# A change to a kernel

A Trainium2 kernel in Tile for eight cores. Each change is traced through the code before it is run; then its result is given, and at the end why.

## The inputs

From the reference program:

~~~python
kernel_name = 'mk_sandwich_d1_jaxref_r4_ddaa05'
_drawn_inputs = setup_float32
def setup_float32(seed: int=0):
    np.random.seed(seed)
    _w = jnp.asarray
    def _L0_attn_setup():
        import jax, jax.numpy as jnp
        import numpy as np
        import math
        D_MODEL = 512
        N_HEADS = 16
        D_HEAD = 128
        BATCH = 2
        SEQ = 512
        key = jax.random.key(0)
        ks = jax.random.split(key, 5)
        std = 0.02
        x = jax.random.normal(ks[0], (BATCH, SEQ, D_MODEL), dtype=jnp.float32)
        W_Q = std * jax.random.normal(ks[1], (N_HEADS, D_HEAD, D_MODEL), dtype=jnp.float32)
        W_K = std * jax.random.normal(ks[2], (N_HEADS, D_HEAD, D_MODEL), dtype=jnp.float32)
        W_V = std * jax.random.normal(ks[3], (N_HEADS, D_HEAD, D_MODEL), dtype=jnp.float32)
        W_O = std * jax.random.normal(ks[4], (N_HEADS, D_MODEL, D_HEAD), dtype=jnp.float32)
        return {'x': x, 'W_Q': W_Q, 'W_K': W_K, 'W_V': W_V, 'W_O': W_O}
    _L0_attn_in = _L0_attn_setup()
    def _L0_ffn_setup():
        import jax, jax.numpy as jnp
        import numpy as np
        D_MODEL = 512
        HIDDEN = int(2 * D_MODEL * 4 / 3)
        def ternary_quant(w):
            s = jnp.mean(jnp.abs(w))
            q = jnp.clip(jnp.round(w / s), -1.0, 1.0) * s
            return w + jax.lax.stop_gradient(q - w)
        key = jax.random.key(0)
        k0, k1, k2, k3 = jax.random.split(key, 4)
        x = jax.random.normal(k0, (4, 1024, D_MODEL), dtype=jnp.float32)
        std_in = 1.0 / np.sqrt(D_MODEL)
        std_h = 1.0 / np.sqrt(HIDDEN)
        w1 = jax.random.uniform(k1, (HIDDEN, D_MODEL), jnp.float32, -std_in, std_in)
        w3 = jax.random.uniform(k2, (HIDDEN, D_MODEL), jnp.float32, -std_in, std_in)
        w2 = jax.random.uniform(k3, (D_MODEL, HIDDEN), jnp.float32, -std_h, std_h)
        return {'x': x, 'w1': w1, 'w3': w3, 'w2': w2}
    _L0_ffn_in = _L0_ffn_setup()
    _d = {'L0_attn_x': _L0_attn_in['x'], 'L0_attn_W_Q': _L0_attn_in['W_Q'], 'L0_attn_W_K': _L0_attn_in['W_K'], 'L0_attn_W_V': _L0_attn_in['W_V'], 'L0_attn_W_O': _L0_attn_in['W_O'], 'L0_ffn_w1': _L0_ffn_in['w1'], 'L0_ffn_w3': _L0_ffn_in['w3'], 'L0_ffn_w2': _L0_ffn_in['w2']}
    _x0 = _d['L0_attn_x']
    _d['L0_attn_x'] = jax.random.normal(jax.random.fold_in(jax.random.key(0), 1), (2, 1024, 512), dtype=_x0.dtype)
    del _x0
    return _d
def setup_float32(seed=0):
    import zlib
    import numpy as np
    out = dict(_drawn_inputs(seed))
    spreads = {}
    factors = {}
    for name, (base, spread) in spreads.items():
        noise = np.random.default_rng([zlib.crc32(name.encode()), seed]).standard_normal(out[name].shape)
        drawn = base * np.exp(spread * noise) if base else spread * noise
        out[name] = jnp.asarray(drawn.astype(out[name].dtype))
    for name, factor in factors.items():
        out[name] = (out[name] * factor).astype(out[name].dtype)
    return out
def setup_inputs():
    return {k: jnp.asarray(v).astype(jnp.bfloat16) for k, v in setup_float32(0).items()}
~~~

## The kernel

This version passes the check below.

~~~python
import math
import ml_dtypes
import numpy as np
from concourse import bass, mybir
F32 = mybir.dt.float32
BF16 = mybir.dt.bfloat16
ALU = mybir.AluOpType
ACTF = mybir.ActivationFunctionType
AX = mybir.AxisListType
D = 512
S = 1024
HID = 1365
HPC = 4
GROUPS = [list(range(8))]
EPS = 1e-5
NCH = 11
CHUNKS = ((0, 512), (512, 256), (768, 256))
def input_shard_spec():
    heads = (("core_b", "hbm"), None, None)
    return {
        "L0_attn_W_Q": heads,
        "L0_attn_W_K": heads,
        "L0_attn_W_V": heads,
        "L0_attn_W_O": heads,
    }
def kernel(tc, ins, outs):
    nc = tc.nc
    out = outs[0]
    x_rows = ins["L0_attn_x"][:, :, :].flatten_outer_dims()
    wq, wk, wv, wo = (ins["L0_attn_W_" + n] for n in "QKVO")
    w1, w3, w2 = ins["L0_ffn_w1"], ins["L0_ffn_w3"], ins["L0_ffn_w2"]
    scale = 1.0 / math.sqrt(128)
    cst = np.zeros((128, 288), np.float32)
    cst[:, 0:128] = np.eye(128)
    for p in range(128):
        cst[p, 128 + (p // 64) * 16 + p % 16] = 1.0
    cst[:, 160:288] = np.triu(np.ones((128, 128)))
    ctable = nc.inline_tensor(cst.astype(ml_dtypes.bfloat16))
    mtab = np.ones((8, 48), np.float32)
    mtab[7, : 1360 - 1317] = 0.0
    mtable = nc.inline_tensor(mtab)
    with (
        tc.tile_pool(name="const", bufs=1) as cp,
        tc.tile_pool(name="work", bufs=2) as wp,
        tc.tile_pool(name="xnp", bufs=4) as xp,
        tc.tile_pool(name="small", bufs=8) as sp,
        tc.tile_pool(name="ps_s", bufs=3, space=bass.MemoryType.PSUM) as ps_s,
        tc.tile_pool(name="ps_z", bufs=2, space=bass.MemoryType.PSUM) as ps_z,
        tc.tile_pool(name="ps_m", bufs=3, space=bass.MemoryType.PSUM) as ps_m,
    ):
        cc_t = cp.tile([128, 288], BF16, name="cc_t")
        nc.sync.dma_start(out=cc_t[:], in_=ctable[:, :])
        ident = cc_t[:, 0:128]
        sel = cc_t[:, 128:160]
        tri = cc_t[:, 160:288]
        nat = {}
        def load_w(n, w, eng):
            tl = wp.tile([128, HPC, D], BF16, name="wnat")
            eng.dma_start(out=tl[:], in_=w[:, :, :].rearrange("h e d -> e h d"))
            nat[n] = tl
        load_w("q", wq, nc.sync)
        pid = nc.partition_id(engines=[mybir.EngineType.SP, mybir.EngineType.Activation])
        base = nc.snap((pid // 4) * 1024)
        xt = []
        for t in range(8):
            xx = cp.tile([128, D], BF16, name=f"x{t}")
            eng = nc.scalar if t % 2 == 0 else nc.sync
            eng.dma_start(out=xx[:], in_=x_rows[bass.ds(base + t * 128, 128), :])
            xt.append(xx)
        load_w("k", wk, nc.sync)
        load_w("v", wv, nc.sync)
        offA = nc.snap(pid * 176)
        offB = nc.s_assert_within(nc.snap(pid * 176 + 128 - (pid // 7) * 43), 0, HID - 48)
        nA = cp.tile([128, 2, D], BF16, name="nA")
        nB = cp.tile([48, 2, D], BF16, name="nB")
        for m, w in ((0, w1), (1, w3)):
            nc.sync.dma_start(out=nA[:, m], in_=w[bass.ds(offA, 128), :])
            nc.sync.dma_start(out=nB[:, m], in_=w[bass.ds(offB, 48), :])
        n2 = cp.tile([128, 4, 176], BF16, name="n2")
        with nc.allow_non_contiguous_dma("w2 column slices"):
            nc.sync.dma_start(out=n2[:, :, 0:128], in_=w2[:, bass.ds(offA, 128)].rearrange("(k p) r -> p k r", p=128))
            nc.sync.dma_start(out=n2[:, :, 128:176], in_=w2[:, bass.ds(offB, 48)].rearrange("(k p) r -> p k r", p=128))
            maskp = cp.tile([48, 1], F32, name="maskp")
            nc.sync.dma_start(out=maskp[:], in_=mtable[bass.ds(pid, 1), :].rearrange("o p -> p o"))
            maskf = cp.tile([128, 48], F32, name="maskf")
            nc.sync.dma_start(out=maskf[:], in_=mtable[bass.ds(pid, 1), :].to_broadcast([128, 48]))
        wonat = cp.tile([128, HPC, 4, 128], BF16, name="wonat")
        for h in range(HPC):
            nc.sync.dma_start(out=wonat[:, h], in_=wo[h, :, :].rearrange("(k p) e -> p k e", p=128))
        xo = []
        for c, (s0, w) in enumerate(CHUNKS):
            J = w // 128
            t_ = cp.tile([32 * J, D], BF16, name=f"xo{c}")
            for j in range(J):
                for b in range(2):
                    q = j * 32 + b * 16
                    nc.sync.dma_start(out=t_[q:q + 16, :],
                                      in_=x_rows[bass.ds(pid * 16 + (b * 1024 + s0 + j * 128), 16), :])
            xo.append(t_)
        ones32 = cp.tile([128, 128], F32, name="ones32")
        nc.vector.memset(ones32[:], 1.0)
        mhalf = cp.tile([128, 1], F32, name="mhalf")
        nc.vector.memset(mhalf[:], -0.5)
        eps_t = cp.tile([128, 1], F32, name="eps_t")
        nc.vector.memset(eps_t[:], EPS)
        def copy(i, o, a):
            if i % 2 == 0:
                nc.vector.tensor_copy(out=o, in_=a)
            else:
                nc.scalar.copy(out=o, in_=a)
        def stats(src, n=128):
            st = sp.tile([n, 6], F32, name="st")
            nc.vector.bn_stats(out=st[:], in_=src)
            mv = sp.tile([n, 2], F32, name="mv")
            nc.vector.bn_aggr(out=mv[:], in_=st[:])
            return mv
        def ln_stats(src, eps, n):
            mv = stats(src, n)
            rstd = sp.tile([n, 1], F32, name="rstd")
            nc.gpsimd.tensor_scalar(out=rstd[:], in0=mv[:, 1:2], scalar1=eps, scalar2=None, op0=ALU.add)
            nc.gpsimd.tensor_tensor(out=rstd[:], in0=rstd[:], in1=mhalf[0:n, :], op=ALU.pow)
            return mv, rstd
        xnT = cp.tile([128, 4, S], BF16, name="xnT")
        wT = {n: cp.tile([128, 4, D], BF16, name=f"w{n}T") for n in "qkv"}
        def weight_T(n):
            for k in range(4):
                pt = ps_m.tile([128, 4, 128], BF16, name="pm")
                for h in range(HPC):
                    nc.tensor.transpose(pt[:, h], nat[n][:, h, k * 128:(k + 1) * 128], ident)
                copy(k, wT[n][:, k, :], pt[:].rearrange("p h e -> p (h e)"))
        def x_tile(t):
            mv = stats(xt[t][:])
            std = sp.tile([128, 1], F32, name="std")
            nc.scalar.activation(out=std[:], in_=mv[:, 1:2], func=ACTF.Sqrt, bias=eps_t[:])
            rstd = sp.tile([128, 1], F32, name="rstd0")
            nc.vector.reciprocal(out=rstd[:], in_=std[:])
            xn = xp.tile([128, D], BF16, name="xn")
            nc.vector.tensor_scalar(out=xn[:], in0=xt[t][:], scalar1=mv[:, 0:1], scalar2=rstd[:],
                                    op0=ALU.subtract, op1=ALU.mult)
            pt = ps_m.tile([128, 4, 128], BF16, name="pm")
            for k in range(4):
                nc.tensor.transpose(pt[:, k], xn[:, k * 128:(k + 1) * 128], ident)
            copy(t, xnT[:, :, t * 128:(t + 1) * 128], pt[:])
        weight_T("q")
        for t in range(8):
            x_tile(t)
        weight_T("k")
        weight_T("v")
        qT = cp.tile([128, HPC, S], BF16, name="qT")
        kT = cp.tile([128, HPC, S], BF16, name="kT")
        v_sb = cp.tile([128, 8, HPC, 129], BF16, name="v_sb")
        nc.gpsimd.memset(v_sb[:, :, :, 128:129], 1.0)
        def project_qk(c, who):
            for h in range(HPC):
                for i, (n, dst) in enumerate((("q", qT), ("k", kT))):
                    p = ps_m.tile([128, 512], F32, name="pm")
                    for k in range(4):
                        nc.tensor.matmul(p[:], lhsT=wT[n][:, k, h * 128:(h + 1) * 128],
                                         rhs=xnT[:, k, c * 512:(c + 1) * 512], start=(k == 0), stop=(k == 3))
                    copy(i * who, dst[:, h, c * 512:(c + 1) * 512], p[:])
        def project_v(t, who):
            p = ps_m.tile([128, 4, 128], F32, name="pm")
            for k in range(4):
                nc.tensor.matmul(p[:].rearrange("p h e -> p (h e)"), lhsT=xnT[:, k, t * 128:(t + 1) * 128],
                                 rhs=wT["v"][:, k, :], start=(k == 0), stop=(k == 3))
            copy(who, v_sb[:, t, :, 0:128], p[:])
        woT = cp.tile([128, HPC, D], BF16, name="woT")
        def out_weight_T():
            for h in range(HPC):
                pt = ps_m.tile([128, 4, 128], BF16, name="pm")
                for k in range(4):
                    nc.tensor.transpose(pt[:, k], wonat[:, h, k], ident)
                copy(0, woT[:, h, :], pt[:].rearrange("p k d -> p (k d)"))
        zT = cp.tile([128, HPC, S], BF16, name="zT")
        lbuf = cp.tile([128, 8, HPC], F32, name="lbuf")
        def attend(c):
            s0, w = CHUNKS[c]
            J = w // 128
            mb = s0 // 128
            nm = mb + J
            segs, banks, off = {}, [], 0
            order = list(range(mb)) + [mb + j for j in range(J)]
            if J == 4:
                order = list(range(mb)) + [mb, mb + 1, mb + 3, mb + 2]
            cur, used = [], 0
            for m in order:
                st = max(0, (m - mb) * 128)
                width = w - st
                if used + width > 512:
                    banks.append((cur, off, used))
                    off, cur, used = off + used, [], 0
                cur.append((m, st, used, width))
                segs[m] = (off + used, st)
                used += width
            banks.append((cur, off, used))
            total = off + used
            zn = wp.tile([128, J, HPC, 128], BF16, name="zn")
            for h in range(HPC):
                pT = wp.tile([128, total], BF16, name="pT")
                for cur, off, used in banks:
                    sc = ps_s.tile([128, 512], F32, name="sc")
                    for m, st, o, width in cur:
                        nc.tensor.matmul(sc[:, o:o + width], lhsT=kT[:, h, m * 128:(m + 1) * 128],
                                         rhs=qT[:, h, s0 + st:s0 + w], start=True, stop=True)
                    nc.scalar.activation(out=pT[:, off:off + used], in_=sc[:, 0:used], func=ACTF.Exp, scale=scale)
                    for m, st, o, width in cur:
                        if m >= mb:
                            d = pT[:, off + o:off + o + 128]
                            nc.vector.tensor_tensor(out=d, in0=d, in1=tri, op=ALU.mult)
                for jp in range(J // 2):
                    z = ps_z.tile([128, 2, 129], F32, name="z")
                    for jj in range(2):
                        j = jp * 2 + jj
                        last = mb + j
                        for m in range(last + 1):
                            o, st = segs[m]
                            o += j * 128 - st
                            nc.tensor.matmul(z[:, jj], lhsT=pT[:, o:o + 128], rhs=v_sb[:, m, h, :],
                                             start=(m == 0), stop=(m == last))
                    rl = sp.tile([128, 2], F32, name="rl")
                    nc.vector.reciprocal(out=rl[:], in_=z[:, :, 128])
                    nc.vector.tensor_tensor(out=zn[:, jp * 2:jp * 2 + 2, h], in0=z[:, :, 0:128],
                                            in1=rl[:].unsqueeze(2).to_broadcast([128, 2, 128]), op=ALU.mult)
            for j in range(J):
                pt = ps_m.tile([128, 4, 128], BF16, name="pm")
                for h in range(HPC):
                    nc.tensor.transpose(pt[:, h], zn[:, j, h], ident)
                copy(j, zT[:, :, s0 + j * 128:s0 + (j + 1) * 128], pt[:])
        def exchange(c):
            s0, w = CHUNKS[c]
            J = w // 128
            send = cp.tile([128, J, D], BF16, name=f"send{c}")
            recv = cp.tile([128, J, D], BF16, name=f"recv{c}")
            for j in range(J):
                p = ps_m.tile([128, 512], F32, name="pm")
                for h in range(HPC):
                    nc.tensor.matmul(p[:], lhsT=zT[:, h, s0 + j * 128:s0 + (j + 1) * 128], rhs=woT[:, h, :],
                                     start=(h == 0), stop=(h == HPC - 1))
                copy(j, send[:, j], p[:])
            with tc.collective(replica_groups=GROUPS, shared_outs=[recv[:]], sems=1) as cc:
                inc = cc.remote_dma_broadcast_einops(recv[:], send[:], remote_sem=cc.sems[0],
                                                     rearrange="R (S a) j d -> S (R a) j d")
                cc.wait_inc(cc.sems[0], inc, acquire=[recv[:]])
            return recv
        fw = {}
        def ffn_weights():
            for m in range(2):
                nc.vector.tensor_scalar(out=nB[:, m], in0=nB[:, m], scalar1=maskp[:], scalar2=None, op0=ALU.mult)
            nc.vector.tensor_tensor(out=n2[:, :, 128:176], in0=n2[:, :, 128:176],
                                    in1=maskf[:].unsqueeze(1).to_broadcast([128, 4, 48]), op=ALU.mult)
            asum = cp.tile([128, 4], F32, name="asum")
            asumB = cp.tile([48, 2], F32, name="asumB")
            nc.vector.tensor_reduce(out=asum[:, 0:2], in_=nA[:], axis=AX.X, op=ALU.add, apply_absolute_value=True)
            nc.vector.tensor_reduce(out=asumB[:], in_=nB[:], axis=AX.X, op=ALU.add, apply_absolute_value=True)
            nc.vector.tensor_reduce(out=asum[:, 2:3], in_=n2[:], axis=AX.XY, op=ALU.add, apply_absolute_value=True)
            nc.vector.tensor_tensor(out=asum[0:48, 0:2], in0=asum[0:48, 0:2], in1=asumB[:], op=ALU.add)
            pm = ps_m.tile([1, 3], F32, name="pm")
            nc.tensor.matmul(pm[:], lhsT=ones32[:, 0:1], rhs=asum[:, 0:3], start=True, stop=True)
            tot_mine = cp.tile([1, 4], F32, name="tot_mine")
            nc.vector.memset(tot_mine[:], 0.0)
            nc.vector.tensor_copy(out=tot_mine[:, 0:3], in_=pm[:])
            tot_all = cp.tile([1, 8, 4], F32, name="tot_all")
            with tc.collective(replica_groups=GROUPS, shared_outs=[tot_all[:]], sems=1) as cc:
                inc = cc.remote_dma_broadcast_einops(tot_all[:], tot_mine[:], remote_sem=cc.sems[0], repeat="R p c -> S p R c")
                cc.wait_inc(cc.sems[0], inc, acquire=[tot_all[:]])
            tot = cp.tile([1, 4], F32, name="tot")
            nc.vector.tensor_reduce(out=tot[:], in_=tot_all[:].rearrange("p r c -> p c r"), axis=AX.X, op=ALU.add)
            pm2 = ps_m.tile([128, 4], F32, name="pm")
            nc.tensor.matmul(pm2[:], lhsT=ones32[0:1, :], rhs=tot[:], start=True, stop=True)
            s_all = cp.tile([128, 3], F32, name="s_all")
            nc.vector.tensor_scalar(out=s_all[:], in0=pm2[:, 0:3], scalar1=1.0 / (HID * D), scalar2=None, op0=ALU.mult)
            inv_s = cp.tile([128, 3], F32, name="inv_s")
            nc.vector.reciprocal(out=inv_s[:], in_=s_all[:])
            half_s1 = cp.tile([128, 1], F32, name="half_s1")
            nc.vector.tensor_scalar(out=half_s1[:], in0=s_all[:, 0:1], scalar1=0.5, scalar2=None, op0=ALU.mult)
            epsf = cp.tile([128, 1], F32, name="epsf")
            nc.vector.tensor_tensor(out=epsf[:], in0=inv_s[:, 0:1], in1=inv_s[:, 1:2], op=ALU.mult)
            nc.vector.tensor_tensor(out=epsf[:], in0=epsf[:], in1=inv_s[:, 2:3], op=ALU.mult)
            nc.vector.tensor_tensor(out=epsf[:], in0=epsf[:], in1=epsf[:], op=ALU.mult)
            nc.vector.tensor_scalar(out=epsf[:], in0=epsf[:], scalar1=4.0 * EPS, scalar2=None, op0=ALU.mult)
            def ternarize(ap, sc):
                nc.vector.tensor_scalar(out=ap, in0=ap, scalar1=sc, scalar2=192.0, op0=ALU.mult, op1=ALU.add)
                nc.vector.tensor_scalar(out=ap, in0=ap, scalar1=191.0, scalar2=193.0, op0=ALU.max, op1=ALU.min)
                nc.vector.tensor_scalar(out=ap, in0=ap, scalar1=192.0, scalar2=None, op0=ALU.subtract)
            for m in range(2):
                ternarize(nA[:, m], inv_s[:, m:m + 1])
                ternarize(nB[:, m], inv_s[0:48, m:m + 1])
            ternarize(n2[:], inv_s[:, 2:3])
            w13m = cp.tile([128, 2 * 4 * 176], BF16, name="w13m")
            for m in range(2):
                pt = ps_m.tile([128, 704], BF16, name="pm")
                for k in range(4):
                    nc.tensor.transpose(pt[:, k * 128:(k + 1) * 128], nA[:, m, k * 128:(k + 1) * 128], ident)
                    nc.tensor.transpose(pt[:, 512 + k * 48:560 + k * 48], nB[:, m, k * 128:(k + 1) * 128], ident[0:48, 0:48])
                copy(0, w13m[:, m * 512:(m + 1) * 512], pt[:, 0:512])
                copy(1, w13m[:, 1024 + m * 192:1024 + (m + 1) * 192], pt[:, 512:704])
            w2mA = cp.tile([128, D], BF16, name="w2mA")
            w2mB = cp.tile([48, D], BF16, name="w2mB")
            pt = ps_m.tile([128, 4, 128], BF16, name="pm")
            for k in range(4):
                nc.tensor.transpose(pt[:, k], n2[:, k, 0:128], ident)
            nc.vector.tensor_copy(out=w2mA[:], in_=pt[:].rearrange("p k d -> p (k d)"))
            pt = ps_m.tile([48, 4, 128], BF16, name="pm")
            for k in range(4):
                nc.tensor.transpose(pt[:, k], n2[:, k, 128:176], ident)
            nc.vector.tensor_copy(out=w2mB[:], in_=pt[:].rearrange("p k d -> p (k d)"))
            w13 = cp.tile([128, 8, 1408], BF16, name="w13")
            w2a = cp.tile([128, 8, D], BF16, name="w2a")
            w2b = cp.tile([128, 3, D], BF16, name="w2b")
            with tc.collective(replica_groups=GROUPS, shared_outs=[w13[:], w2a[:], w2b[:]], sems=1) as cc:
                inc = cc.remote_dma_broadcast_einops(w13[:], w13m[:], remote_sem=cc.sems[0], repeat="R p f -> S p R f")
                inc += cc.remote_dma_broadcast_einops(w2a[:], w2mA[:], remote_sem=cc.sems[0],
                                                      repeat="R p d -> S p R d")
                inc += cc.remote_dma_broadcast_einops(w2b[:], w2mB[:], remote_sem=cc.sems[0],
                                                      repeat="R (i j) d -> S (R j) i d", sizes={"i": 3})
                cc.wait_inc(cc.sems[0], inc, acquire=[w13[:], w2a[:], w2b[:]])
            w13B = cp.tile([128, 8, 3, 8, 16], BF16, name="w13B")
            for i in range(3):
                nc.vector.tensor_copy(
                    out=w13B[:, :, i],
                    in_=w13[:, :, 1024:1408].rearrange("p r (m i j) -> p m i r j", m=8, i=3)[:, :, i],
                )
            def w13_chunk(i, m, k):
                if i < 8:
                    o = m * 512 + k * 128
                    return w13[:, i, o:o + 128]
                return w13B[:, m * 4 + k, i - 8].rearrange("p r j -> p (r j)")
            fw.update(chunk=w13_chunk, w2a=w2a, w2b=w2b, half_s1=half_s1, epsf=epsf)
        def ffn(c, recv):
            s0, w = CHUNKS[c]
            J = w // 128
            T = 32 * J
            acc = ps_m.tile([T, 512], F32, name="pm")
            for j in range(J):
                nc.tensor.matmul(acc[j * 32:(j + 1) * 32, :], lhsT=sel, rhs=recv[:, j, :], start=True, stop=True)
            mv, rstd = ln_stats(acc[:], EPS, T)
            x1 = wp.tile([T, D], F32, name="x1")
            nc.vector.tensor_scalar(out=x1[:], in0=acc[:], scalar1=mv[:, 0:1], scalar2=rstd[:],
                                    op0=ALU.subtract, op1=ALU.mult)
            nc.vector.tensor_tensor(out=x1[:], in0=x1[:], in1=xo[c][:], op=ALU.add)
            mv, rstd = ln_stats(x1[:], EPS, T)
            xn2 = wp.tile([T, D], BF16, name="xn2")
            nc.vector.tensor_scalar(out=xn2[:], in0=x1[:], scalar1=mv[:, 0:1], scalar2=rstd[:],
                                    op0=ALU.subtract, op1=ALU.mult)
            pt = ps_m.tile([128, 4, T], BF16, name="pm")
            for k in range(4):
                nc.tensor.transpose(pt[:, k], xn2[:, k * 128:(k + 1) * 128], ident[0:T, 0:T])
            xn2T = wp.tile([128, 4, T], BF16, name="xn2T")
            nc.scalar.copy(out=xn2T[:], in_=pt[:])
            g = wp.tile([128, NCH, T], BF16, name="g")
            G = 512 // T
            for i0 in range(0, NCH, G):
                n = min(G, NCH - i0)
                h1 = ps_m.tile([128, G, T], F32, name="pm")
                h3 = ps_m.tile([128, G, T], F32, name="pm")
                for m, hp in ((0, h1), (1, h3)):
                    for i in range(n):
                        for k in range(4):
                            nc.tensor.matmul(hp[:, i], lhsT=fw["chunk"](i0 + i, m, k),
                                             rhs=xn2T[:, k, :], start=(k == 0), stop=(k == 3))
                th = wp.tile([128, G, T], F32, name="th")
                nc.scalar.activation(out=th[:, 0:n], in_=h1[:, 0:n], func=ACTF.Tanh, scale=fw["half_s1"][:])
                nc.vector.scalar_tensor_tensor(out=th[:, 0:n], in0=th[:, 0:n], scalar=1.0, in1=h1[:, 0:n],
                                               op0=ALU.add, op1=ALU.mult)
                nc.vector.tensor_tensor(out=g[:, i0:i0 + n], in0=th[:, 0:n], in1=h3[:, 0:n], op=ALU.mult)
            y = ps_m.tile([T, 512], F32, name="pm")
            for i in range(NCH):
                rhs = fw["w2a"][:, i, :] if i < 8 else fw["w2b"][:, i - 8, :]
                nc.tensor.matmul(y[:], lhsT=g[:, i], rhs=rhs, start=(i == 0), stop=(i == NCH - 1))
            mv, rstd = ln_stats(y[:], fw["epsf"][0:T, :], T)
            y2 = wp.tile([T, D], F32, name="y2")
            nc.vector.tensor_scalar(out=y2[:], in0=y[:], scalar1=mv[:, 0:1], scalar2=rstd[:],
                                    op0=ALU.subtract, op1=ALU.mult)
            fin = cp.tile([T, D], BF16, name=f"fin{c}")
            nc.vector.tensor_tensor(out=fin[:], in0=y2[:], in1=x1[:], op=ALU.add)
            every = wp.tile([T, 8, D], BF16, name="every")
            with tc.collective(replica_groups=GROUPS, shared_outs=[every[:]], sems=1) as cc:
                inc = cc.remote_dma_broadcast_einops(every[:], fin[:], remote_sem=cc.sems[0], repeat="R p f -> S p R f")
                cc.wait_inc(cc.sems[0], inc, acquire=[every[:]])
            for j in range(J):
                for b in range(2):
                    o = s0 + j * 128
                    q = j * 32 + b * 16
                    eng = nc.sync if (j + b) % 2 == 0 else nc.scalar
                    eng.dma_start(out=out[b, o:o + 128, :].rearrange("(r a) d -> a r d", r=8),
                                  in_=every[q:q + 16, :, :])
        project_qk(0, 1)
        for t in range(4):
            project_v(t, t)
        attend(0)
        project_qk(1, 0)
        ffn_weights()
        for t in range(4, 8):
            project_v(t, 0)
        out_weight_T()
        r = [None] * len(CHUNKS)
        r[0] = exchange(0)
        for c in range(1, len(CHUNKS)):
            attend(c)
            r[c] = exchange(c)
            ffn(c - 1, r[c - 1])
        ffn(len(CHUNKS) - 1, r[-1])
~~~

## The check

Each version is built for the chip and then run in the instruction-level simulator with its race detector on. The run must end, and the outputs must be finite and agree with the reference within bounds. A version can fail by a data race, a semaphore race, a deadlock, NaN or inf, wrong values, a read of memory that it has not written, or a refusal by the build. The simulator fills memory that was never written with NaN and refuses most reads of bytes that still belong to an earlier tile. Tile gives a tile its slot at its first write; tiles of one tag take their slots in the order in which the code first writes them, while other ready work may be reordered; a deadlock over slots is found when the kernel is built.

## Change 1, to the kernel above

~~~diff
--- before.py
+++ after.py
@@ -61,14 +61,15 @@
         load_w("q", wq, nc.sync)
         pid = nc.partition_id(engines=[mybir.EngineType.SP, mybir.EngineType.Activation])
         base = nc.snap((pid // 4) * 1024)
-        xt = []
-        for t in range(8):
-            xx = cp.tile([128, D], BF16, name=f"x{t}")
-            eng = nc.scalar if t % 2 == 0 else nc.sync
-            eng.dma_start(out=xx[:], in_=x_rows[bass.ds(base + t * 128, 128), :])
-            xt.append(xx)
-        load_w("k", wk, nc.sync)
-        load_w("v", wv, nc.sync)
+        xt2 = []
+        for t2 in range(4):
+            xx = cp.tile([128, 2, D], BF16, name=f"x{t2}")
+            eng = nc.scalar if t2 % 2 == 0 else nc.sync
+            eng.dma_start(out=xx[:], in_=x_rows[bass.ds(base + t2 * 256, 256), :].rearrange("(t p) d -> p t d", p=128))
+            xt2.append(xx)
+            if t2 == 1:
+                load_w("k", wk, nc.sync)
+        load_w("v", wv, nc.scalar)
         offA = nc.snap(pid * 176)
         offB = nc.s_assert_within(nc.snap(pid * 176 + 128 - (pid // 7) * 43), 0, HID - 48)
         nA = cp.tile([128, 2, D], BF16, name="nA")
@@ -128,24 +129,26 @@
                 for h in range(HPC):
                     nc.tensor.transpose(pt[:, h], nat[n][:, h, k * 128:(k + 1) * 128], ident)
                 copy(k, wT[n][:, k, :], pt[:].rearrange("p h e -> p (h e)"))
-        def x_tile(t):
-            mv = stats(xt[t][:])
-            std = sp.tile([128, 1], F32, name="std")
-            nc.scalar.activation(out=std[:], in_=mv[:, 1:2], func=ACTF.Sqrt, bias=eps_t[:])
-            rstd = sp.tile([128, 1], F32, name="rstd0")
-            nc.vector.reciprocal(out=rstd[:], in_=std[:])
-            xn = xp.tile([128, D], BF16, name="xn")
-            nc.vector.tensor_scalar(out=xn[:], in0=xt[t][:], scalar1=mv[:, 0:1], scalar2=rstd[:],
-                                    op0=ALU.subtract, op1=ALU.mult)
-            pt = ps_m.tile([128, 4, 128], BF16, name="pm")
-            for k in range(4):
-                nc.tensor.transpose(pt[:, k], xn[:, k * 128:(k + 1) * 128], ident)
-            copy(t, xnT[:, :, t * 128:(t + 1) * 128], pt[:])
-        weight_T("q")
-        for t in range(8):
-            x_tile(t)
-        weight_T("k")
-        weight_T("v")
+        def x_pair(t2):
+            xx = xt2[t2]
+            mv = sp.tile([128, 2, 2], F32, name="mv2")
+            for i in range(2):
+                st = sp.tile([128, 6], F32, name="st")
+                nc.vector.bn_stats(out=st[:], in_=xx[:, i])
+                nc.vector.bn_aggr(out=mv[:, i], in_=st[:])
+            rstd = sp.tile([128, 2], F32, name="rstd2")
+            nc.gpsimd.tensor_scalar(out=rstd[:], in0=mv[:, :, 1], scalar1=EPS, scalar2=None, op0=ALU.add)
+            nc.gpsimd.tensor_tensor(out=rstd[:], in0=rstd[:], in1=mhalf[:, 0:1].to_broadcast([128, 2]), op=ALU.pow)
+            for i in range(2):
+                t = t2 * 2 + i
+                xn = xp.tile([128, D], BF16, name="xn")
+                eng = nc.vector if i == 0 else nc.gpsimd
+                eng.tensor_scalar(out=xn[:], in0=xx[:, i], scalar1=mv[:, i, 0:1], scalar2=rstd[:, i:i + 1],
+                                  op0=ALU.subtract, op1=ALU.mult)
+                pt = ps_m.tile([128, 4, 128], BF16, name="pm")
+                for k in range(4):
+                    nc.tensor.transpose(pt[:, k], xn[:, k * 128:(k + 1) * 128], ident)
+                copy(1, xnT[:, :, t * 128:(t + 1) * 128], pt[:])
         qT = cp.tile([128, HPC, S], BF16, name="qT")
         kT = cp.tile([128, HPC, S], BF16, name="kT")
         v_sb = cp.tile([128, 8, HPC, 129], BF16, name="v_sb")
@@ -230,17 +233,17 @@
             s0, w = CHUNKS[c]
             J = w // 128
             send = cp.tile([128, J, D], BF16, name=f"send{c}")
-            recv = cp.tile([128, J, D], BF16, name=f"recv{c}")
+            recv = recvs[c]
             for j in range(J):
                 p = ps_m.tile([128, 512], F32, name="pm")
                 for h in range(HPC):
                     nc.tensor.matmul(p[:], lhsT=zT[:, h, s0 + j * 128:s0 + (j + 1) * 128], rhs=woT[:, h, :],
                                      start=(h == 0), stop=(h == HPC - 1))
                 copy(j, send[:, j], p[:])
-            with tc.collective(replica_groups=GROUPS, shared_outs=[recv[:]], sems=1) as cc:
-                inc = cc.remote_dma_broadcast_einops(recv[:], send[:], remote_sem=cc.sems[0],
-                                                     rearrange="R (S a) j d -> S (R a) j d")
-                cc.wait_inc(cc.sems[0], inc, acquire=[recv[:]])
+            cc = hold["cc"]
+            inc = cc.remote_dma_broadcast_einops(recv[:], send[:], remote_sem=cc.sems[2 + c],
+                                                 rearrange="R (S a) j d -> S (R a) j d")
+            cc.wait_inc(cc.sems[2 + c], inc, acquire=[recv[:]], expected_ns=2500)
             return recv
         fw = {}
         def ffn_weights():
@@ -259,10 +262,9 @@
             tot_mine = cp.tile([1, 4], F32, name="tot_mine")
             nc.vector.memset(tot_mine[:], 0.0)
             nc.vector.tensor_copy(out=tot_mine[:, 0:3], in_=pm[:])
-            tot_all = cp.tile([1, 8, 4], F32, name="tot_all")
-            with tc.collective(replica_groups=GROUPS, shared_outs=[tot_all[:]], sems=1) as cc:
-                inc = cc.remote_dma_broadcast_einops(tot_all[:], tot_mine[:], remote_sem=cc.sems[0], repeat="R p c -> S p R c")
-                cc.wait_inc(cc.sems[0], inc, acquire=[tot_all[:]])
+            cc = hold["cc"]
+            inc = cc.remote_dma_broadcast_einops(tot_all[:], tot_mine[:], remote_sem=cc.sems[0], repeat="R p c -> S p R c")
+            cc.wait_inc(cc.sems[0], inc, acquire=[tot_all[:]], expected_ns=2000)
             tot = cp.tile([1, 4], F32, name="tot")
             nc.vector.tensor_reduce(out=tot[:], in_=tot_all[:].rearrange("p r c -> p c r"), axis=AX.X, op=ALU.add)
             pm2 = ps_m.tile([128, 4], F32, name="pm")
@@ -304,16 +306,12 @@
             for k in range(4):
                 nc.tensor.transpose(pt[:, k], n2[:, k, 128:176], ident)
             nc.vector.tensor_copy(out=w2mB[:], in_=pt[:].rearrange("p k d -> p (k d)"))
-            w13 = cp.tile([128, 8, 1408], BF16, name="w13")
-            w2a = cp.tile([128, 8, D], BF16, name="w2a")
-            w2b = cp.tile([128, 3, D], BF16, name="w2b")
-            with tc.collective(replica_groups=GROUPS, shared_outs=[w13[:], w2a[:], w2b[:]], sems=1) as cc:
-                inc = cc.remote_dma_broadcast_einops(w13[:], w13m[:], remote_sem=cc.sems[0], repeat="R p f -> S p R f")
-                inc += cc.remote_dma_broadcast_einops(w2a[:], w2mA[:], remote_sem=cc.sems[0],
-                                                      repeat="R p d -> S p R d")
-                inc += cc.remote_dma_broadcast_einops(w2b[:], w2mB[:], remote_sem=cc.sems[0],
-                                                      repeat="R (i j) d -> S (R j) i d", sizes={"i": 3})
-                cc.wait_inc(cc.sems[0], inc, acquire=[w13[:], w2a[:], w2b[:]])
+            inc = cc.remote_dma_broadcast_einops(w13[:], w13m[:], remote_sem=cc.sems[1], repeat="R p f -> S p R f")
+            inc += cc.remote_dma_broadcast_einops(w2a[:], w2mA[:], remote_sem=cc.sems[1],
+                                                  repeat="R p d -> S p R d")
+            inc += cc.remote_dma_broadcast_einops(w2b[:], w2mB[:], remote_sem=cc.sems[1],
+                                                  repeat="R (i j) d -> S (R j) i d", sizes={"i": 3})
+            cc.wait_inc(cc.sems[1], inc, acquire=[w13[:], w2a[:], w2b[:]], expected_ns=13000)
             w13B = cp.tile([128, 8, 3, 8, 16], BF16, name="w13B")
             for i in range(3):
                 nc.vector.tensor_copy(
@@ -373,10 +371,10 @@
                                     op0=ALU.subtract, op1=ALU.mult)
             fin = cp.tile([T, D], BF16, name=f"fin{c}")
             nc.vector.tensor_tensor(out=fin[:], in0=y2[:], in1=x1[:], op=ALU.add)
-            every = wp.tile([T, 8, D], BF16, name="every")
-            with tc.collective(replica_groups=GROUPS, shared_outs=[every[:]], sems=1) as cc:
-                inc = cc.remote_dma_broadcast_einops(every[:], fin[:], remote_sem=cc.sems[0], repeat="R p f -> S p R f")
-                cc.wait_inc(cc.sems[0], inc, acquire=[every[:]])
+            every = everys[c]
+            cc = hold["cc"]
+            inc = cc.remote_dma_broadcast_einops(every[:], fin[:], remote_sem=cc.sems[5 + c], repeat="R p f -> S p R f")
+            cc.wait_inc(cc.sems[5 + c], inc, acquire=[every[:]], expected_ns=3500)
             for j in range(J):
                 for b in range(2):
                     o = s0 + j * 128
@@ -384,19 +382,38 @@
                     eng = nc.sync if (j + b) % 2 == 0 else nc.scalar
                     eng.dma_start(out=out[b, o:o + 128, :].rearrange("(r a) d -> a r d", r=8),
                                   in_=every[q:q + 16, :, :])
-        project_qk(0, 1)
-        for t in range(4):
-            project_v(t, t)
-        attend(0)
-        project_qk(1, 0)
-        ffn_weights()
-        for t in range(4, 8):
-            project_v(t, 0)
-        out_weight_T()
-        r = [None] * len(CHUNKS)
-        r[0] = exchange(0)
-        for c in range(1, len(CHUNKS)):
-            attend(c)
-            r[c] = exchange(c)
-            ffn(c - 1, r[c - 1])
-        ffn(len(CHUNKS) - 1, r[-1])
+        hold = {}
+        def program():
+            weight_T("q")
+            x_pair(0)
+            x_pair(1)
+            weight_T("k")
+            project_qk(0, 1)
+            x_pair(2)
+            x_pair(3)
+            weight_T("v")
+            for t in range(4):
+                project_v(t, t)
+            ffn_weights()
+            attend(0)
+            project_qk(1, 0)
+            for t in range(4, 8):
+                project_v(t, 0)
+            out_weight_T()
+            r = [None] * len(CHUNKS)
+            r[0] = exchange(0)
+            for c in range(1, len(CHUNKS)):
+                attend(c)
+                r[c] = exchange(c)
+            for c in range(len(CHUNKS)):
+                ffn(c, r[c])
+        recvs = [cp.tile([128, w // 128, D], BF16, name=f"recv{c}") for c, (s0, w) in enumerate(CHUNKS)]
+        everys = [cp.tile([w // 4, 8, D], BF16, name=f"every{c}") for c, (s0, w) in enumerate(CHUNKS)]
+        tot_all = cp.tile([1, 8, 4], F32, name="tot_all")
+        w13 = cp.tile([128, 8, 1408], BF16, name="w13")
+        w2a = cp.tile([128, 8, D], BF16, name="w2a")
+        w2b = cp.tile([128, 3, D], BF16, name="w2b")
+        shared = [t[:] for t in recvs + everys + [tot_all, w13, w2a, w2b]]
+        with tc.collective(replica_groups=GROUPS, shared_outs=shared, sems=8) as cc:
+            hold["cc"] = cc
+            program()
~~~

### Trace

1. The hunks, in order.
 - Loads: eight `x{t}` tiles of [128, D] become four of [128, 2, D]. `load_w("k")` moves after the second x load, and `load_w("v")` moves to the scalar queue.
 - `x_tile` becomes `x_pair`, with new `small` tags `mv2` and `rstd2`, GpSimd arithmetic, and a scalar copy out of `pm`. The `weight_T` calls move away.
 - `exchange`: `recv` comes from `recvs`; semaphore `2 + c`.
 - `ffn_weights`: `tot_all`, `w13`, `w2a`, `w2b` are created outside; semaphores 0 and 1.
 - `ffn`: `every` leaves `wp` for `everys[c]` in `cp`; semaphore `5 + c`.
 - Main: one collective with eight semaphores encloses `program()`, and all `ffn` calls come last.

2. Loads. For t2=0 the view covers rows base..base+255, with `(t p) d -> p t d`: xx[p, i] is row base + i*128 + p. For t2=3 the last row is base + 1023. With base 0 or 1024 and 2048 rows, this stays inside. `x_pair` writes `xnT` columns t*128 with t = 2*t2 + i, from 0 to 7, matching the rows loaded.

3. Can the v load on the scalar queue block its own release? Tag `wnat` has two slots: q takes the first, k the second, v waits for q. The q readers are sixteen transposes in `weight_T("q")`. Its four `pm` tiles use three slots, so the fourth needs one of the first three to be copied out. One such copy is k=0, hence `nc.vector.tensor_copy`. All q reads therefore end without any scalar copy, and the v load's wait is met. Then `weight_T("k")` and `weight_T("v")` read their own tiles. No cycle.

4. `x_pair` operands. `mv[:, i]` is two fp32 from `bn_aggr`, written for i=0 and 1 before `mv[:, :, 1]` is read. `rstd` is written by the add, then raised to -0.5 with `mhalf` broadcast to two columns; `mhalf` is set by an earlier `memset`. GpSimd touches `mv`, `rstd`, `mhalf`, `xx`, `xn`, all SBUF, so the Trainium skill's bar on GpSimd reaching PSUM is not met. Its `tensor_scalar` takes [128, 1] fp32 scalars from SBUF. The transposes write 4 × 128 bf16 = 1024 bytes, one bank, and the scalar copy reads it. Consecutive GpSimd operations keep to the same partitions. This stage closes.

5. Do the moved calls read unwritten data? `project_qk(0, 1)` needs `wT["q"]`, `wT["k"]` and `xnT` columns 0..511. Pairs 0 and 1 write columns 0..511, and both weight transposes precede it. `project_v(0..3)` comes after `weight_T("v")`. `attend(0)` reads `qT`, `kT` columns 0..511 and `v_sb` tiles 0..3. `project_qk(1, 0)` and `project_v(4..7)` precede `attend(1)`. `out_weight_T` precedes `exchange(0)`. `fw` is filled before any `ffn`. Every producer stands first.

6. Semaphores. Totals use 0, weights 1, `exchange` 2, 3, 4, final gathers 5, 6, 7. That is eight indices for `sems=8`, each with one wait. The three weight broadcasts share index 1, but the wait takes the sum `inc`, so only all three meet it. No wait can be met by another step's increments.

7. What did the removed blocks guard? Each opened before remote writes into its own buffer. Now every remote destination is a distinct tile named in `shared`: three `recvs`, three `everys`, `tot_all`, `w13`, `w2a`, `w2b`. No destination is reused, so an early sender cannot overwrite data still being read. Each read follows its `acquire`. `hold["cc"]` is assigned before `program()`, and `recvs` exist before the closures run.

8. Slots with `ffn` last: `r[0]`, `r[1]`, `r[2]` are all separate `cp` tiles, so holding three costs no wait. `ffn` keeps its old `pm` order: `acc` is read before `pt`, then `h1`, `h3`, then `y`, within three slots. PSUM remains 3 + 2 + 3 = 8 banks.

9. Does SBUF still hold it? `every` used two 8192-byte slots in `wp`; now three `cp` tiles take 24576, a growth of 8192 per partition. Bytes of `cp`:
 - `cc_t` 576, x 8192, `nA` and `nB` 4096, `n2` 1408, masks 224, `wonat` 4096, `xo` 3072, `ones32` 512, `mhalf` and `eps_t` 64: 22240.
 - `xnT` 8192, `wT` 12288, `qT` and `kT` 16384, `v_sb` 8256, `woT` 4096, `zT` 8192, `lbuf` 128: 57536, running 79776.
 - `send` 8192, `recv` 8192, small statistics tiles 384: running 96544.
 - `w13m` 2816, `w2mA` and `w2mB` 2048, `w13` 22528, `w2a` 8192, `w2b` 3072, `w13B` 6144, `fin` 3072, `everys` 24576: running 168992.

10. The `wp` pool, two slots a tag: `wnat` 8192, `zn` 8192, `pT` 7680 (the widest total is 6*256 + 256 + 128 = 1920 bf16), `x1` 4096, `xn2` 2048, `xn2T` 2048, `g` 5632, `th` 4096, `y2` 4096: 46080. `xp` is 4 × 1024 = 4096. `sp` has six tags of eight 32-byte slots: 1536. The sum is 168992 + 46080 + 4096 + 1536 = 220704 bytes.

11. The limit. The Trainium skill's SBUF page gives 224 KiB active per partition and about 208 KiB usable after the 16 KiB descriptor scratch: 212992 bytes. The old kernel's sum by the same count is 220704 - 8192 = 212512, under by 480, consistent with its passing. The new sum is over by 7712. Even without the never-written `lbuf` (128), the excess remains. Tiles of 64 partitions give nothing back, since their bytes are reserved on all partitions. `cp` has one slot per name, so the three `everys` cannot share.

12. Weighing. Dataflow, semaphores, slot waits and operands close. The one fault found is space: the move of `every` into three constant tiles exceeds the documented usable partition. It would be met at the build, before any run. The remaining doubt is whether the builder reserves the full 16 KiB when no GpSimd DMA is printed. The forecast is a refusal for lack of SBUF.

Verdict before the run: the build refuses it (chance of passing: 32 in 100).

### Result

The version was refused by the build.

~~~text
ValueError: Not enough space for pool "work" with 45 kb per partition, max_allocated=0 in MemoryType.SB. There was 42.8125 kb per partition left
Pool allocated at kernel.py:55
~~~

## Trying a fix

Steps 9 to 11 found this overflow. Pool "work" is step 10's 46080 bytes, the message's 45 kb; its 42.8125 kb left is 43840 bytes, short 2240. `xnp` (4096) and `small` (1536) likely still follow: 7872. Reusing `zn` slots for `xx` frees 8192 and keeps every remote destination distinct.

~~~diff
--- before.py
+++ after.py
@@ -64,5 +64,5 @@
         xt2 = []
         for t2 in range(4):
-            xx = cp.tile([128, 2, D], BF16, name=f"x{t2}")
+            xx = wp.tile([128, 2, D], BF16, name="zn")
             eng = nc.scalar if t2 % 2 == 0 else nc.sync
             eng.dma_start(out=xx[:], in_=x_rows[bass.ds(base + t2 * 256, 256), :].rearrange("(t p) d -> p t d", p=128))
~~~

The four x tiles leave `const`, so 50.8125 kb should remain for `work`, still 45 kb because 2048-byte x tiles fit the 4096-byte `zn` slots. After `xnp` and `small`, 320 bytes stay free. Loads 2 and 3 now wait for pairs 0 and 1, and `attend` for the later pairs; none of those pairs needs a later load. The thin margin and the single collective, not yet run, remain the risks. Chance of passing: 77 in 100.

The patched version passed the check.

The run confirms that the `zn` slots hold the `xx` tiles and that the rest of change 1 passes; it was simulated, not run on a chip. It does not show the 320 bytes. The patch cures the fault: 8192 bytes are no longer requested. It gives up having all four x loads free to start at once. Elsewhere, `wonat` under the tag `wnat` would free 4096, too little alone; not run.

## Why change 1 failed

The rule comes from the build's message: the bytes per partition of the pools open at the same time must fit together in what SBUF offers. The Trainium skill's SBUF page, with about 208 KiB usable, explains the amount. Before the change, the tag `every` of `wp` rotated two slots of 8192 bytes, whatever the number of chunks. The three `everys` of `cp` have a slot each, and the two of 64 partitions save nothing.

On a chip. The build refuses this version, so no program exists and nothing reaches a chip.

The trace in hindsight. The forecast was right. Steps 9 to 11 decided it, and their counts hold to within 160 bytes. The shortage in the message is smaller than step 11's 7712 because the space left is consistent with only `cp` having been taken. With `xnp` and `small` added it becomes 7872, which is 7712 plus 160 bytes that no printed line accounts for. The result settles the doubt in step 12: the space offered falls within 160 bytes of the page's usable figure, so the scratch is in effect withheld. The patched version keeps the semaphores of step 6, the distinct destinations of step 7 and the call order of step 8.

To carry over. When a change adds slots or moves tiles between pools, as from a two-slot tag into one constant tile per chunk, add up every pool open at the same time per partition in bytes against the usable size, counting a 64-partition tile at its full bytes.
